# A change to a kernel

A Trainium2 kernel in raw Bass. Each change is traced through the code before it is run; then its result is given, and at the end why.

## The inputs

From the reference program:

~~~python
kernel_name = 'mk_decoder_preln_d2_seqx_r8_6da7cf'
~~~

The reference program's inputs, by name, type and shape:

~~~text
x: float32 [16, 128, 128]
ctx_1024: float32 [16, 128, 128]
L0_attn_mask: bool [256, 256]
L0_attn_Wq: float32 [128, 128]
L0_attn_Wk: float32 [128, 128]
L0_attn_Wv: float32 [128, 128]
L0_attn_Wout: float32 [128, 128]
L0_xattn_w_out: float32 [128, 128]
L0_xattn_b_out: float32 [128]
L0_ffn_W_exp: float32 [128, 512]
L0_ffn_b_exp: float32 [512]
L0_ffn_up_weights: float32 [9, 256, 2, 2]
L0_ffn_up_bias: float32 [512]
L0_ffn_down_weights: float32 [9, 256, 2, 2]
L0_ffn_W_con: float32 [512, 128]
L0_ffn_b_con: float32 [128]
L0_ffn_down_bias: float32 [128]
L1_attn_W_Q: float32 [512, 128]
L1_attn_W_K: float32 [512, 128]
L1_attn_W_V: float32 [512, 128]
L1_attn_W_g_w: float32 [512, 128]
L1_attn_W_g_b: float32 [512]
L1_attn_W_O: float32 [128, 512]
L1_attn_decay_log: float32 [8]
L1_xattn_Wq: float32 [128, 128]
L1_xattn_bq: float32 [128]
L1_xattn_Wk: float32 [128, 128]
L1_xattn_bk: float32 [128]
L1_xattn_Wv: float32 [128, 128]
L1_xattn_bv: float32 [128]
L1_xattn_Wo: float32 [128, 128]
L1_xattn_bo: float32 [128]
L1_ffn_Wr: float32 [128, 8]
L1_ffn_br: float32 [8]
L1_ffn_W1: float32 [8, 128, 512]
L1_ffn_b1: float32 [8, 512]
L1_ffn_W2: float32 [8, 512, 128]
L1_ffn_b2: float32 [8, 128]
~~~

## The kernel

This version passes the check below. Parts that the changes do not touch are left out, as marked.

~~~python
import numpy as np
from contextlib import ExitStack
import concourse.bass as bass
from concourse import mybir
FP32 = mybir.dt.float32
BF16 = mybir.dt.bfloat16
I32 = mybir.dt.int32
U32 = mybir.dt.uint32
ALU = mybir.AluOpType
ACT = mybir.ActivationFunctionType
AX = mybir.AxisListType
B = 16
T = 128
D = 128
EPS = 1e-5
G, J = 4, 4
DH = D // (G * J)
EARLY, LATE = slice(0, 12), slice(12, B)
class Core:
    def __init__(self, nc, ctx):
        self.nc, self.ctx = nc, ctx
        self.x = self.sb("x", [T, B, D])
        self.stats = self.sb("stats", [T, B, 6])
        self.mean = self.sb("mean", [T, B, 1])
        self.rstd = self.sb("rstd", [T, B, 1])
        self.dev = self.sb("dev", [T, B])
        self.var = self.sb("var", [T, B])
# ... lines 28 to 32 left out
        self.bank = [ctx.enter_context(nc.psum_tensor(f"bank{i}", [128, 512], FP32)) for i in range(8)]
        self.layer_sems = []
    def sb(self, name, shape, dt=FP32):
        return self.ctx.enter_context(self.nc.sbuf_tensor(name, shape, dt))
# ... lines 37 to 39 left out
    def sems(self, layer, names):
        return [self.sem(f"{layer}_{n}") for n in names.split()]
# ... lines 42 to 51 left out
    st, mean, dev, var = core.stats[:, seqs, :], core.mean[:, seqs, 0], core.dev[:, seqs], core.var[:, seqs]
# ... lines 53 to 61 left out
def inverse_deviation(core, pool, seqs, s_var, s_rstd):
    pool.wait_ge(s_var, 6)
    pool.tensor_tensor(core.var[:, seqs], core.var[:, seqs], core.eps[:, seqs], ALU.add).then_inc(s_rstd, 1)
    pool.wait_ge(s_rstd, 1)
    pool.tensor_tensor(core.rstd[:, seqs, 0], core.var[:, seqs], core.neg_half[:, seqs], ALU.pow)\
        .then_inc(s_rstd, 1)
def normalise(core, dve, dst, b):
    return dve.tensor_scalar(dst, core.x[:, b, :], core.mean[:, b, :], core.rstd[:, b, :],
                             ALU.subtract, ALU.mult)
class AttnMem:
    def __init__(self, core, part):
        def sb(name, shape, dt=FP32):
            return part.enter_context(core.nc.sbuf_tensor(name, shape, dt))
# ... lines 75 to 90 left out
        self.wq, self.wk, self.wv = (sb(f"at_{w}", [D, D]) for w in ("wq", "wk", "wv"))
        self.ctx = sb("at_ctx", [T, B, D])
        self.bias = sb("at_bias", [T, D])
Q = 4
K_SLOTS = 3
GROUPS = B // Q
# ... lines 97 to 107 left out
     x_done, folded, bias_folded, bias_out, bias_back) = core.sems(
# ... lines 109 to 116 left out
    scale = float(DH) ** -0.5
# ... lines 118 to 302 left out
            def normalise(s):
                g, b = s // Q, s % B
                if s % Q == 0:
                    act.wait_ge(rstd, 3 * (g + 1))
                    if g >= 2:
                        act.wait_ge(x_res, g - 1)
                act.activation(m.n[:, g % 2, s % Q, :], core.x[:, b, :], ACT.Identity,
                               bias=m.shift[:, b:b + 1], scale=core.rstd[:, b, :]).then_inc(normed, 1)
# ... lines 311 to 400 left out
            def finish(s):
                b = s % B
                dve.wait_ge(mixed, s + 2)
                if s % Q == 0:
                    dve.wait_ge(x_res, s // Q + 1)
                dve.tensor_tensor(core.x[:, b, :], bank_o[:, 2 * T:3 * T], core.x[:, b, :], ALU.add)\
                    .then_inc(x_done, 1)
# ... lines 408 to 564 left out
class FoldMem:
    def __init__(self, core, part):
        sb = core.sb
        def sb_part(name, shape):
            return part.enter_context(core.nc.sbuf_tensor(name, shape, FP32))
# ... lines 570 to 574 left out
        self.out_bias = sb("fo_out_bias", [T, 2, D])
# ... lines 576 to 589 left out
def feed_forward(core, f):
    nc = core.nc
    (folded_turned, folded_copied, s_var, s_rstd, stat, next_var, next_rstd, normed, turned, n_copied, biased,
     up_done, gelu_done, down_done, x_done) = core.sems(
# ... lines 594 to 597 left out
    groups = B // Q
    with ExitStack() as ctx:
        def sb(name, shape):
            return ctx.enter_context(nc.sbuf_tensor(name, shape, FP32))
# ... lines 602 to 605 left out
        with nc.Block() as block:
            @block.vector
            def _(dve):
                def prepare(q):
                    for i in range(Q):
                        normalise(core, dve, n[:, i, :], Q * q + i).then_inc(normed, 1)
                    dve.wait_ge(turned, q + 1)
                    dve.tensor_copy(nT[:, :], bank_n[:, :]).then_inc(n_copied, 1)
                def finish(q):
# ... lines 615 to 635 left out
            def _(pool):
# ... lines 637 to 644 left out
            def _(act):
# ... lines 646 to 658 left out
            def _(pe):
# ... lines 660 to 706 left out
class LinMem:
    def __init__(self, core):
        sb = core.sb
        self.wq, self.wk, self.wv, self.wg = (sb(f"li_{w}", [D, C4 * 128]) for w in ("wq", "wk", "wv", "wg"))
        self.wo = sb("li_wo", [128, C4, D])
        self.gate_bias = sb("li_gate_bias", [128, C4])
        self.decay = sb("li_decay", [T, H4])
        self.gap = sb("li_gap", [T, T])
# ... lines 715 to 721 stand in the diff
     y_done, y_turned, gated, out_done, x_done) = core.sems(
        "li",
# ... lines 724 to 729 stand in the diff
    half = H4 // 2
# ... lines 731 to 739 stand in the diff
        exp_k, exp_q = sb("li_exp_k", [128, C4, T]), sb("li_exp_q", [128, C4, T])
        phi_k = sb("li_phi_k", [128, C4, T])
        phi_q = sb("li_phi_q", [128, C4, T])
        v = sb("li_v", [T, H4, V1])
        tanh = sb("li_tanh", [128, C4, T])
        am = sb("li_am", [T, H4, T])
# ... lines 746 to 755 stand in the diff
                    if not first:
                        dve.wait_ge(turned, b)
                    normalise(core, dve, n[:, :], b).then_inc(normed, 1)
# ... lines 759 to 766 left out
                def decay(b):
                    dve.wait_ge(a_done, b + 1)
                    for i in range(2):
                        dve.tensor_tensor(am[:, half * i:half * i + half, :],
                                          bank_a[i][:, :].rearrange("p (h t) -> p h t", h=half),
                                          m.mask[:, half * i:half * i + half, :], ALU.mult).then_inc(decayed, 1)
                def divide(b):
# ... lines 774 to 779 left out
                    dve.reciprocal(inv[:, :], den[:, :]).then_inc(inv_done, 1)
# ... lines 781 to 786 left out
                def gate(b):
                    dve.wait_ge(y_turned, b + 1)
                    dve.wait_ge(tanhed, b + 1)
                    dve.scalar_tensor_tensor(out=yT[:, :, :], in0=tanh[:, :, :], scalar=1.0,
                                             in1=by_chunk(bank_y[:, :]), op0=ALU.add, op1=ALU.mult)\
                        .then_inc(gated, 1)
                def finish(b):
                    dve.wait_ge(out_done, b + 1)
                    dve.tensor_tensor(core.x[:, b, :], bank_z[:, 0:D], core.x[:, b, :], ALU.add).then_inc(x_done, 1)
                    dve.wait_ge(x_done, b + 1)
                    dve.bn_stats(core.stats[:, b, :], core.x[:, b, :]).then_inc(stat, 1)
                def step(b, first=False, left=2):
# ... lines 799 to 808 left out
                    if left >= 1:
                        phi_q_of(b + 1)
                prepare(0, first=True)
                dve.memset(v[:, :, K4:V1], 1.0).then_inc(zeroed, 1)
                variance(core, dve, LATE, s_var)
                dve.wait_ge(s_rstd, 2)
                dve.wait_ge(zeroed, 1)
                phi_k_of(0)
                prepare(1)
                phi_q_of(0)
# ... lines 819 to 836 stand in the diff
                    act.wait_ge(turned, b + 1)
                    act.activation(nT[:, :], bank_v[:, 0:T], ACT.Copy).then_inc(n_copied, 1)
                def features(b):
                    for i, (proj, bank, clip, ex) in enumerate(((k_proj, bank_k, clip_k, exp_k),
                                                                (q_proj, bank_q, clip_q, exp_q))):
                        act.wait_ge(proj, b + 1)
                        act.activation(clip[:, :, :], by_chunk(bank[:, :]), ACT.Relu, scale=-1.0)\
                            .then_inc(clipped, 1)
                        act.wait_ge(clipped, 2 * b + i + 1)
                        act.activation(ex[:, :, :], clip[:, :, :], ACT.Exp, scale=-1.0).then_inc(raised, 1)
                def values(b, first=False):
                    act.wait_ge(v_proj, b + 1)
                    if first:
                        act.wait_ge(zeroed, 1)
                    act.activation(v[:, :, 0:K4], bank_v[:, :].rearrange("p (h w) -> p h w", h=H4), ACT.Copy)\
                        .then_inc(v_copied, 1)
                def gates(b, first=False):
                    act.wait_ge(gate_proj, b + 1)
                    if not first:
                        act.wait_ge(gated, b)
                    for c in range(C4):
                        ins = act.activation(tanh[:, c, :], bank_g[:, c * T:(c + 1) * T], ACT.Tanh,
                                             bias=m.gate_bias[:, c:c + 1], scale=0.5)
# ... lines 860 to 862 left out
                values(0, first=True)
                turn(1)
                gates(0, first=True)
                with act.Fori(1, B - 1) as b:
                    features(b)
                    values(b)
                    turn(b + 1)
                    gates(b)
# ... lines 871 to 876 stand in the diff
                    pe.wait_ge(v_copied, b)
                    pe.wait_ge(normed, b + 1)
                    pe.transpose(bank_v[:, 0:T], n[:, :], core.ident[:, :]).then_inc(turned, 1)
                def project(b, w, bank, proj):
                    for c in range(C4):
                        mm = pe.matmul(bank[:, c * T:(c + 1) * T], w[:, c * 128:(c + 1) * 128], nT[:, :],
                                       start=True, stop=True)
                    mm.then_inc(proj, 1)
# ... lines 885 to 888 left out
                def project_v(b):
                    pe.matmul(bank_v[:, :], nT[:, :], m.wv[:, :], start=True, stop=True).then_inc(v_proj, 1)
# ... lines 891 to 894 left out
                def attend(b):
# ... lines 896 to 902 left out
                def numerator(b, first=False):
# ... lines 904 to 913 left out
                def turn_y(b):
                    pe.wait_ge(y_done, 2 * b + 2)
                    for c in range(C4):
                        mm = pe.transpose(bank_y[:, c * T:(c + 1) * T],
                                          y[:, 2 * c:2 * c + 2, :].rearrange("p h w -> p (h w)"), core.ident[:, :])
                    mm.then_inc(y_turned, 1)
                def out(b):
                    pe.wait_ge(gated, b + 1)
                    for c in range(C4):
                        mm = pe.matmul(bank_z[:, 0:D], yT[:, c, :], m.wo[:, c, :],
                                       start=(c == 0), stop=(c == C4 - 1))
                    mm.then_inc(out_done, 1)
# ... lines 926 to 938 left out
                pe.wait_ge(m.loaded, 80)
                pe.wait_ge(normed, 1)
# ... lines 941 to 943 left out
                project_g(0, first=True)
                turn(1)
                step(0, first=True)
# ... lines 947 to 1202 stand in the diff
                        pe.wait_ge(zc_copied, b)
                    pe.wait_ge(ctx_loaded[g % 2], 16 * (g // 2 + 1))
# ... lines 1205 to 1236 stand in the diff
                    mm = pe.transpose(core.bank[4][:, i * 128:(i + 1) * 128], pick[:, i, 0, :], core.ident[:, :])
                mm.then_inc(k_turned, 1)
                pe.wait_ge(k_copied, 1)
                for r, k in enumerate((CAS, SAC)):
                    pe.matmul(core.bank[5 + r][:, 0:BH], dft[:, k, :], kern_t[:, :], start=True, stop=True)\
                        .then_inc(k_spec, 1)
# ... lines 1243 to 1265 stand in the diff
CAP = -(-12 * B * T // (10 * E6))
REST = CAP - 256
# ... lines 1268 to 1282 left out
class RouteMem:
    def __init__(self, core):
        sb = core.sb
        self.wr, self.br = sb("ro_wr", [D, E6]), sb("ro_br", [T, E6])
        self.iota = sb("ro_iota", [T, E6])
# ... lines 1288 to 1297 left out
        self.loaded, = core.sems("rc", "loaded")
    def load(self, sp, a):
        for dst, src in ((self.wr, a["L1_ffn_Wr"]), (self.br, a["L1_ffn_br"].partition_broadcast(T)),
                         (self.iota, a["c_expert"].partition_broadcast(T)),
                         (self.same, a["c_same"]), (self.earlier, a["c_earlier"]), (self.lanes, a["c_iota"]),
                         (self.lane, a["c_lane"]), (self.place, a["c_place"]),
                         (self.kinds, a["c_kinds"].partition_broadcast(T)), (self.spare, a["c_spare"])):
# ... lines 1305 to 1310 left out
def experts(core, m, a, out):
    nc = core.nc
    groups = B // Q
# ... lines 1314 to 1316 left out
    wr, br, iota, trial_bits, same, earlier, lanes, lane, place, kinds, spare, b1, b2 = (
# ... lines 1318 to 1321 left out
     warmed, w_in0, w_in1, x_part, x_done, x_out) = core.sems(
# ... lines 1323 to 1344 left out
    with ExitStack() as ctx:
        def sb(name, shape, dt=FP32):
            return ctx.enter_context(nc.sbuf_tensor(name, shape, dt))
# ... lines 1348 to 1351 left out
        pick = [sb(f"mo_pick{k}", [T, B, E6]) for k in range(2)]
# ... lines 1353 to 1386 left out
        def fetch(eng, g):
            seqs = slice(Q * g, Q * g + Q)
# ... lines 1389 to 1393 left out
        with nc.Block() as block:
# ... lines 1395 to 1599 left out
            def _(dve):
# ... lines 1601 to 1606 left out
                def prepare(g):
                    for b in range(Q * g, Q * g + Q):
                        normalise(core, dve, n[:, b, 0:D], b).then_inc(normed, 1)
# ... lines 1610 to 1642 left out
                scaled = done(dve.tensor_tensor(ex[:, :, :], ex[:, :, :], per_token(tot[:, :]), ALU.mult))
# ... lines 1644 to 1650 left out
                for i in range(ROUNDS):
# ... lines 1652 to 1655 left out
                    for seqs in PIECES:
                        count = seqs.stop - seqs.start
# ... lines 1658 to 1663 left out
                    last = done(dve.scalar_tensor_tensor(
# ... lines 1665 to 1709 left out
                def mark(e):
                    if e >= 2:
                        dve.wait_ge(mapped, e - 1)
                    for k in range(2):
                        seqs = slice(B // 2 * k, B // 2 * k + B // 2)
# ... lines 1715 to 1717 left out
                def index(e):
                    pair, odd = divmod(e, 2)
# ... lines 1720 to 1731 left out
                def gate(e):
# ... lines 1733 to 1749 left out
                for g in range(groups):
                    seqs = slice(Q * g, Q * g + Q)
# ... lines 1752 to 1755 left out
                    dve.tensor_tensor(core.x[:, seqs, :], core.x[:, seqs, :], got[:, 1, seqs, :], ALU.add)\
                        .then_inc(x_done, 1)
def decoder(nc, a, out):
    with ExitStack() as ctx:
        core = Core(nc, ctx)
        lin = LinMem(core)
        with ExitStack() as part:
            f = FoldMem(core, part)
            m = AttnMem(core, part)
            attention(core, m, f, lin, a)
# ... lines 1766 to 1774 stand in the diff
    c = {"c_ident": np.eye(128, dtype=np.float32)}
    c["c_mask_j"] = (p[:, None] // DH % J == np.arange(J)).astype(np.float32)
# ... lines 1777 to 1781 left out
    c["c_dft"] = np.concatenate([cos, sin, cos + sin, cos - sin], axis=1).astype(np.float32)
    c["c_iota"] = np.tile(p.astype(np.float32), (128, 1))
    c["c_expert"] = (np.arange(E6) - E6).astype(np.float32)
    row = p % E6
    odd = row % 2
# ... lines 1787 to 1807 left out
        for _ in range(n):
# ... lines 1809 to 1821 left out
        for _ in range(k):
# ... lines 1823 to 1860 left out
~~~

## The check

Each version is built for the chip and then run in the instruction-level simulator with its race detector on. The run must end, and the outputs must be finite and agree with the reference within bounds. A version can fail by a data race, a semaphore race, a deadlock, NaN or inf, wrong values, a read of memory that it has not written, or a refusal by the build. The simulator fills memory that was never written with NaN and refuses most reads of bytes that still belong to an earlier tile.

## Change 1, to the kernel above

~~~diff
--- before.py
+++ after.py
@@ -715,7 +715,48 @@
         self.tri = sb("li_tri", [T, T])
         self.mask = sb("li_mask", [T, H4, T])
         self.loaded = core.keep_sem("li_loaded")
-def linear_attention(core, m, au, a):
+NH5 = 16
+D5 = D // NH5
+TOP = 4
+COS, SIN, CAS, SAC = range(4)
+BH = B * NH5
+HALVES = BH // 128
+class AutoMem:
+    def __init__(self, core):
+        sb = core.sb
+        self.dft = sb("au_dft", [T, 4, T])
+        self.inv = sb("au_inv", [T, T])
+        self.wq, self.wk, self.wv, self.wo = (sb(f"au_{w}", [D, D]) for w in ("wq", "wk", "wv", "wo"))
+        self.bias = [sb(f"au_bias_{w}", [T, Q, D]) for w in ("q", "k", "v")]
+        self.out_bias = sb("au_out_bias", [T, D])
+        self.iota = sb("au_iota", [128, T])
+        self.ctx = sb("au_ctx", [T, 2, Q, D])
+        self.loaded, self.zeroed, self.scaled = core.sems("ac", "loaded zeroed scaled")
+        self.ctx_loaded = core.sems("ac", "ctx_loaded0 ctx_loaded1")
+    def load_ctx(self, sp, a, g):
+        sp.dma_start(self.ctx[:, g % 2, :, :], a["ctx_1024"][Q * g:Q * g + Q].rearrange("b t d -> t b d"))\
+            .then_inc(self.ctx_loaded[g % 2], 16)
+    def load(self, sp, a):
+        sp.dma_start(self.dft[:, :, :], a["c_dft"].rearrange("p (k t) -> p k t", k=4)).then_inc(self.loaded, 16)
+        for dst, src in ((self.wq, "auto_WqT"), (self.wk, "auto_WkT"), (self.wv, "auto_WvT"), (self.wo, "auto_WoT"),
+                         (self.iota, "c_iota")):
+            sp.dma_start(dst[:, :], a[src]).then_inc(self.loaded, 16)
+        sp.dma_start(self.out_bias[:, :], a["L1_xattn_bo"].partition_broadcast(T)).then_inc(self.loaded, 16)
+        self.load_ctx(sp, a, 0)
+        self.load_ctx(sp, a, 1)
+        sp.wait_ge(self.zeroed, 3)
+        for dst, src in zip(self.bias, ("L1_xattn_bq", "L1_xattn_bk", "L1_xattn_bv")):
+            for i in range(Q):
+                sp.dma_start(dst[0:1, i, :], a[src].unsqueeze(0)).then_inc(self.loaded, 16)
+    def make_constants(self, pool):
+        for t in self.bias:
+            pool.memset(t[:, :, :], 0.0).then_inc(self.zeroed, 1)
+        pool.wait_ge(self.loaded, 16 * (7 + 3 * Q))
+        for t in self.bias:
+            pool.tensor_scalar(t[0:1, :, :], t[0:1, :, :], float(T), None, ALU.mult).then_inc(self.scaled, 1)
+        pool.tensor_scalar(self.inv[:, :], self.dft[:, CAS, :], 1.0 / T, None, ALU.mult).then_inc(self.scaled, 1)
+        pool.wait_ge(self.scaled, 4)
+def linear_and_correlation(core, m, au, ro, a):
     nc = core.nc
     (s_var, s_rstd, stat, next_var, next_rstd, normed, turned, n_copied, k_proj, q_proj, gate_proj, v_proj,
      clipped, raised, tanhed, v_copied, zeroed, phi_done, a_done, decayed, num_done, den_done, inv_done,
@@ -724,6 +765,16 @@
         "var rstd stat next_var next_rstd normed turned n_copied k_proj q_proj gate_proj v_proj clipped "
         "raised tanhed v_copied zeroed phi_done a_done decayed num_done den_done inv_done y_done y_turned "
         "gated out_done x_done")
+    (au_var, au_rstd, au_stat, ro_var, ro_rstd, au_normed, q_turned, c_turned, zq_copied, zc_copied, projected,
+     spectra, odd_done, even_done, diff_done, summed, corr_done, corr_copied, top, idx, coded, w_sum, w_exp,
+     kernels, k_turned, k_copied, k_spec, k_spec_copied, biased, y_cos_done, y_sin_done, conv_done, o_done,
+     o_copied, wo_done, au_x_done) = core.sems(
+        "au",
+        "var rstd stat ro_var ro_rstd normed q_turned c_turned zq_copied zc_copied projected spectra "
+        "odd_done even_done diff_done summed corr_done corr_copied top idx coded w_sum w_exp kernels "
+        "k_turned k_copied k_spec k_spec_copied biased y_cos_done y_sin_done conv_done o_done o_copied "
+        "wo_done x_done")
+    groups = B // Q
     bank_q, bank_k, bank_g, bank_v = core.bank[0:4]
     bank_a, bank_num = core.bank[4:6], core.bank[6:8]
     bank_y, bank_z = core.bank[6:8]
@@ -731,9 +782,15 @@
     V1 = K4 + 1
     def by_chunk(ap):
         return ap.rearrange("p (c t) -> p c t", c=C4)
+    dft, inv_dft, wq, wk, wv, wo, iota, cx = au.dft, au.inv, au.wq, au.wk, au.wv, au.wo, au.iota, au.ctx
+    bias, out_bias, ctx_loaded = au.bias, au.out_bias, au.ctx_loaded
+    bank_zq, bank_zc = core.bank[0:2]
+    bank_qc, bank_qs, bank_ke, bank_ko, bank_vc, bank_vs = core.bank[2:8]
+    def four(ap):
+        return ap.rearrange("p (i d) -> p i d", i=Q)
     with ExitStack() as ctx:
-        def sb(name, shape):
-            return ctx.enter_context(nc.sbuf_tensor(name, shape, FP32))
+        def sb(name, shape, dt=FP32):
+            return ctx.enter_context(nc.sbuf_tensor(name, shape, dt))
         n = sb("li_n", [T, D])
         nT = sb("li_nT", [D, T])
         clip_k, clip_q = sb("li_clip_k", [128, C4, T]), sb("li_clip_q", [128, C4, T])
@@ -746,10 +803,39 @@
         den, inv = sb("li_den", [T, H4]), sb("li_inv", [T, H4])
         y = sb("li_y", [T, H4, K4])
         yT = sb("li_yT", [128, C4, T])
+        n_au = sb("au_n", [T, 2, Q, D])
+        zq = sb("au_zq", [D, 2, 2, T])
+        zc = sb("au_zc", [D, 2, 2, T])
+        q_cas, q_sac = sb("au_q_cas", [T, Q, D]), sb("au_q_sac", [T, Q, D])
+        k_even = sb("au_k_even", [T, Q, D])
+        even, odd = sb("au_even", [T, 2, Q, D]), sb("au_odd", [T, 2, Q, D])
+        v_cos, v_sin = sb("au_v_cos", [T, B, D]), sb("au_v_sin", [T, B, D])
+        spec = sb("au_spec", [T, B, NH5])
+        corr = sb("au_corr", [128, HALVES, T])
+        top_v = sb("au_top_v", [128, HALVES, 8])
+        top_i = sb("au_top_i", [128, HALVES, 8], U32)
+        lag = sb("au_lag", [128, HALVES, 8])
+        w, w_tot, w_inv = sb("au_w", [128, HALVES, TOP]), sb("au_w_tot", [128, HALVES]), sb("au_w_inv", [128, HALVES])
+        pick = sb("au_pick", [128, HALVES, TOP, T])
+        kern_t = sb("au_kern_t", [T, BH])
+        k_sp = sb("au_k_sp", [T, 2, B, NH5])
+        y_cos, y_sin = sb("au_y", [T, B, D]), sb("au_y_sin", [T, B, D])
+        oT = sb("au_oT", [D, 2, T])
+        def by_head(eng, y_cos, v, r, g, done):
+            seqs = slice(Q * g, Q * g + Q)
+            k = k_sp[:, r, seqs, :].rearrange("p b h -> p (b h)").unsqueeze(2).to_broadcast([T, Q * NH5, D5])
+            eng.tensor_tensor(y_cos[:, seqs, :].rearrange("p i (h d) -> p (i h) d", d=D5),
+                              v[:, seqs, :].rearrange("p i (h d) -> p (i h) d", d=D5), k, ALU.mult)\
+                .then_inc(done, 1)
         with nc.Block() as block:
             @block.sync
             def _(sp):
                 au.load(sp, a)
+                ro.load(sp, a)
+                for g in range(2, groups):
+                    sp.wait_ge(c_turned, Q * (g - 1))
+                    au.load_ctx(sp, a, g)
+                sp.wait_ge(ro.loaded, 16 * 13)
             @block.vector
             def _(dve):
                 def prepare(b, first=False):
@@ -819,18 +905,126 @@
                 step(0, first=True)
                 with dve.Fori(1, B - 2) as b:
                     step(b)
+                dve.wait_ge(stat, EARLY.stop)
+                variance(core, dve, EARLY, next_var)
                 step(B - 2, left=1)
-                variance(core, dve, EARLY, next_var)
-                step(B - 1, left=0)
+                def au_prepare(g, par):
+                    for i in range(Q):
+                        normalise(core, dve, n_au[:, par, i, :], Q * g + i).then_inc(au_normed, 1)
+                def correlate(g, par):
+                    dve.wait_ge(projected, Q * (g + 1))
+                    for dst, bank, b in ((q_cas[:, :, :], bank_qc, bias[0]), (k_even[:, :, :], bank_ke, bias[1]),
+                                         (q_sac[:, :, :], bank_qs, bias[0])):
+                        dve.tensor_tensor(dst, four(bank[:, :]), b[:, :, :], ALU.add).then_inc(spectra, 1)
+                    dve.wait_ge(spectra, 5 * g + 3)
+                    dve.tensor_tensor(odd[:, par, :, :], four(bank_ko[:, :]), q_sac[:, :, :], ALU.mult)\
+                        .then_inc(odd_done, 1)
+                    dve.tensor_tensor(v_cos[:, Q * g:Q * g + Q, :], four(bank_vc[:, :]), bias[2][:, :, :], ALU.add)\
+                        .then_inc(spectra, 1)
+                    dve.tensor_copy(v_sin[:, Q * g:Q * g + Q, :], four(bank_vs[:, :])).then_inc(spectra, 1)
+                def head_sums(g, par):
+                    dve.wait_ge(diff_done, g + 1)
+                    dve.tensor_reduce(spec[:, bass.ds(Q * g, Q), :],
+                                      even[:, par, :, :].rearrange("p i (h d) -> p i h d", d=D5), AX.X, ALU.add)\
+                        .then_inc(summed, 1)
+                dve.wait_ge(next_rstd, 2)
+                gate(B - 2)
+                decay(B - 1)
+                finish(B - 2)
+                au_prepare(0, 0)
+                divide(B - 1)
                 gate(B - 1)
                 finish(B - 1)
                 dve.wait_ge(stat, B)
+                variance(core, dve, LATE, au_var)
+                au_prepare(1, 1)
+                dve.wait_ge(au_rstd, 2)
+                for g in range(groups):
+                    correlate(g, g % 2)
+                    if g + 2 < groups:
+                        dve.wait_ge(q_turned, Q * (g + 1))
+                        au_prepare(g + 2, g % 2)
+                    head_sums(g, g % 2)
+                for i in range(HALVES):
+                    dve.wait_ge(corr_copied, i + 1)
+                    dve.max(top_v[:, i, :], corr[:, i, :]).then_inc(top, 1)
+                dve.wait_ge(top, HALVES)
+                for i in range(HALVES):
+                    dve.max_index(top_i[:, i, :], top_v[:, i, :], corr[:, i, :]).then_inc(idx, 1)
+                dve.tensor_tensor(w[:, :, :], top_v[:, :, 0:TOP], top_v[:, :, 0:1].to_broadcast([128, HALVES, TOP]),
+                                  ALU.subtract).then_inc(coded, 1)
+                dve.wait_ge(idx, HALVES)
+                dve.tensor_copy(lag[:, :, :], top_i[:, :, :]).then_inc(coded, 1)
+                dve.wait_ge(w_exp, 1)
+                dve.tensor_reduce(w_tot[:, :], w[:, :, :], AX.X, ALU.add).then_inc(w_sum, 1)
+                dve.wait_ge(w_sum, 1)
+                dve.reciprocal(w_inv[:, :], w_tot[:, :]).then_inc(w_sum, 1)
+                dve.wait_ge(w_sum, 2)
+                dve.tensor_tensor(w[:, :, :], w[:, :, :], w_inv[:, :].unsqueeze(2).to_broadcast([128, HALVES, TOP]),
+                                  ALU.mult).then_inc(w_sum, 1)
+                dve.wait_ge(w_sum, 3)
+                dve.wait_ge(coded, 2)
+                for i in range(HALVES):
+                    for k in range(TOP):
+                        dve.tensor_scalar(pick[:, i, k, :], iota[:, :], lag[:, i, k:k + 1], w[:, i, k:k + 1],
+                                          ALU.is_equal, ALU.mult).then_inc(kernels, 1)
+                count = HALVES * TOP
+                for step in (2, 1):
+                    dve.wait_ge(kernels, count)
+                    dve.tensor_tensor(pick[:, :, 0:step, :], pick[:, :, 0:step, :], pick[:, :, step:2 * step, :],
+                                      ALU.add).then_inc(kernels, 1)
+                    count += 1
+                def convolve(g):
+                    seqs = slice(Q * g, Q * g + Q)
+                    dve.wait_ge(y_cos_done, g + 1)
+                    dve.wait_ge(y_sin_done, g + 1)
+                    dve.tensor_tensor(y_cos[:, seqs, :], y_cos[:, seqs, :], y_sin[:, seqs, :], ALU.add)\
+                        .then_inc(conv_done, 1)
+                def au_finish(g):
+                    dve.wait_ge(wo_done, Q * (g + 1))
+                    dve.tensor_tensor(core.x[:, Q * g:Q * g + Q, :], four(core.bank[2 + g % 2][:, :]),
+                                      core.x[:, Q * g:Q * g + Q, :], ALU.add).then_inc(au_x_done, 1)
+                    dve.wait_ge(au_x_done, g + 1)
+                    for b in range(Q * g, Q * g + Q):
+                        dve.bn_stats(core.stats[:, b, :], core.x[:, b, :]).then_inc(au_stat, 1)
+                dve.wait_ge(k_spec_copied, 2)
+                dve.wait_ge(biased, B)
+                by_head(dve, y_cos, v_cos, 0, 0, y_cos_done)
+                for g in range(1, groups):
+                    by_head(dve, y_cos, v_cos, 0, g, y_cos_done)
+                    convolve(g - 1)
+                convolve(groups - 1)
+                for g in range(groups):
+                    if g == groups - 1:
+                        dve.wait_ge(au_stat, EARLY.stop)
+                        variance(core, dve, EARLY, ro_var)
+                    au_finish(g)
+                dve.wait_ge(au_stat, B)
             @block.gpsimd
             def _(pool):
                 inverse_deviation(core, pool, LATE, s_var, s_rstd)
                 au.make_constants(pool)
                 inverse_deviation(core, pool, EARLY, next_var, next_rstd)
-                pool.wait_ge(next_rstd, 2)
+                inverse_deviation(core, pool, LATE, au_var, au_rstd)
+                for g in range(groups):
+                    par = g % 2
+                    pool.wait_ge(spectra, 5 * g + 2)
+                    if g >= 2:
+                        pool.wait_ge(summed, g - 1)
+                    pool.tensor_tensor(even[:, par, :, :], q_cas[:, :, :], k_even[:, :, :], ALU.mult)\
+                        .then_inc(even_done, 1)
+                    pool.wait_ge(odd_done, g + 1)
+                    pool.wait_ge(even_done, g + 1)
+                    pool.tensor_tensor(even[:, par, :, :], even[:, par, :, :], odd[:, par, :, :], ALU.subtract)\
+                        .then_inc(diff_done, 1)
+                pool.wait_ge(au_normed, B)
+                with pool.Fori(0, B) as b:
+                    pool.tensor_tensor(core.x[:, b, :], core.x[:, b, :], out_bias[:, :], ALU.add).then_inc(biased, 1)
+                pool.wait_ge(k_spec_copied, 2)
+                for g in range(groups):
+                    by_head(pool, y_sin, v_sin, 1, g, y_sin_done)
+                inverse_deviation(core, pool, EARLY, ro_var, ro_rstd)
+                pool.wait_ge(ro_rstd, 2)
             @block.scalar
             def _(act):
                 def turn(b):
@@ -871,6 +1065,42 @@
                 features(B - 1)
                 values(B - 1)
                 gates(B - 1)
+                def copy_transforms(b, par, reused=True):
+                    act.wait_ge(q_turned, b + 1)
+                    if reused:
+                        act.wait_ge(projected, b - 1)
+                    act.activation(zq[:, par, :, :], bank_zq[:, 0:2 * T].rearrange("p (k t) -> p k t", k=2),
+                                   ACT.Copy).then_inc(zq_copied, 1)
+                    act.wait_ge(c_turned, b + 1)
+                    act.activation(zc[:, par, :, :], bank_zc[:, 0:2 * T].rearrange("p (k t) -> p k t", k=2),
+                                   ACT.Copy).then_inc(zc_copied, 1)
+                for par in range(2):
+                    copy_transforms(par, par, reused=False)
+                with act.Fori(1, B // 2) as i:
+                    for par in range(2):
+                        copy_transforms(2 * i + par, par)
+                for i in range(HALVES):
+                    act.wait_ge(corr_done, i + 1)
+                    act.activation(corr[:, i, :], core.bank[i][:, 0:T], ACT.Copy, scale=1.0 / D5)\
+                        .then_inc(corr_copied, 1)
+                act.wait_ge(coded, 1)
+                act.activation(w[:, :, :], w[:, :, :], ACT.Exp).then_inc(w_exp, 1)
+                act.wait_ge(k_turned, 1)
+                act.activation(kern_t[:, :], core.bank[4][:, 0:BH], ACT.Copy).then_inc(k_copied, 1)
+                for r in range(2):
+                    act.wait_ge(k_spec, r + 1)
+                    act.activation(k_sp[:, r, :, :], core.bank[5 + r][:, 0:BH].rearrange("p (b h) -> p b h", b=B),
+                                   ACT.Copy).then_inc(k_spec_copied, 1)
+                def copy_o(b, par, reused=True):
+                    act.wait_ge(o_done, b + 1)
+                    if reused:
+                        act.wait_ge(wo_done, b - 1)
+                    act.activation(oT[:, par, :], core.bank[par][:, 0:T], ACT.Copy).then_inc(o_copied, 1)
+                for par in range(2):
+                    copy_o(par, par, reused=False)
+                with act.Fori(1, B // 2) as i:
+                    for par in range(2):
+                        copy_o(2 * i + par, par)
             @block.tensor
             def _(pe):
                 def turn(b):
@@ -947,256 +1177,12 @@
                 with pe.Fori(1, B - 2) as b:
                     step(b)
                 step(B - 2, left=1)
-                step(B - 1, left=0)
-                out(B - 1)
-NH5 = 16
-D5 = D // NH5
-TOP = 4
-COS, SIN, CAS, SAC = range(4)
-BH = B * NH5
-HALVES = BH // 128
-class AutoMem:
-    def __init__(self, core):
-        sb = core.sb
-        self.dft = sb("au_dft", [T, 4, T])
-        self.inv = sb("au_inv", [T, T])
-        self.wq, self.wk, self.wv, self.wo = (sb(f"au_{w}", [D, D]) for w in ("wq", "wk", "wv", "wo"))
-        self.bias = [sb(f"au_bias_{w}", [T, Q, D]) for w in ("q", "k", "v")]
-        self.out_bias = sb("au_out_bias", [T, D])
-        self.iota = sb("au_iota", [128, T])
-        self.ctx = sb("au_ctx", [T, 2, Q, D])
-        self.loaded, self.zeroed, self.scaled = core.sems("ac", "loaded zeroed scaled")
-        self.ctx_loaded = core.sems("ac", "ctx_loaded0 ctx_loaded1")
-    def load_ctx(self, sp, a, g):
-        sp.dma_start(self.ctx[:, g % 2, :, :], a["ctx_1024"][Q * g:Q * g + Q].rearrange("b t d -> t b d"))\
-            .then_inc(self.ctx_loaded[g % 2], 16)
-    def load(self, sp, a):
-        sp.dma_start(self.dft[:, :, :], a["c_dft"].rearrange("p (k t) -> p k t", k=4)).then_inc(self.loaded, 16)
-        for dst, src in ((self.wq, "auto_WqT"), (self.wk, "auto_WkT"), (self.wv, "auto_WvT"), (self.wo, "auto_WoT"),
-                         (self.iota, "c_iota")):
-            sp.dma_start(dst[:, :], a[src]).then_inc(self.loaded, 16)
-        sp.dma_start(self.out_bias[:, :], a["L1_xattn_bo"].partition_broadcast(T)).then_inc(self.loaded, 16)
-        self.load_ctx(sp, a, 0)
-        self.load_ctx(sp, a, 1)
-        sp.wait_ge(self.zeroed, 3)
-        for dst, src in zip(self.bias, ("L1_xattn_bq", "L1_xattn_bk", "L1_xattn_bv")):
-            for i in range(Q):
-                sp.dma_start(dst[0:1, i, :], a[src].unsqueeze(0)).then_inc(self.loaded, 16)
-    def make_constants(self, pool):
-        for t in self.bias:
-            pool.memset(t[:, :, :], 0.0).then_inc(self.zeroed, 1)
-        pool.wait_ge(self.loaded, 16 * (7 + 3 * Q))
-        for t in self.bias:
-            pool.tensor_scalar(t[0:1, :, :], t[0:1, :, :], float(T), None, ALU.mult).then_inc(self.scaled, 1)
-        pool.tensor_scalar(self.inv[:, :], self.dft[:, CAS, :], 1.0 / T, None, ALU.mult).then_inc(self.scaled, 1)
-        pool.wait_ge(self.scaled, 4)
-def autocorrelation(core, m, ro, a):
-    nc = core.nc
-    groups = B // Q
-    (s_var, s_rstd, stat, next_var, next_rstd, normed, q_turned, c_turned, zq_copied, zc_copied, projected,
-     spectra, odd_done, even_done, diff_done, summed, corr_done, corr_copied, top, idx, coded, w_sum, w_exp,
-     kernels, k_turned, k_copied, k_spec, k_spec_copied, biased, y_cos_done, y_sin_done, y_done, o_done,
-     o_copied, out_done, x_done) = core.sems(
-        "au",
-        "var rstd stat next_var next_rstd normed q_turned c_turned zq_copied zc_copied projected spectra "
-        "odd_done even_done diff_done summed corr_done corr_copied top idx coded w_sum w_exp kernels "
-        "k_turned k_copied k_spec k_spec_copied biased y_cos_done y_sin_done y_done o_done o_copied "
-        "out_done x_done")
-    dft, inv, wq, wk, wv, wo, iota, cx = m.dft, m.inv, m.wq, m.wk, m.wv, m.wo, m.iota, m.ctx
-    bias, out_bias, ctx_loaded = m.bias, m.out_bias, m.ctx_loaded
-    bank_zq, bank_zc = core.bank[0:2]
-    bank_qc, bank_qs, bank_ke, bank_ko, bank_vc, bank_vs = core.bank[2:8]
-    def four(ap):
-        return ap.rearrange("p (i d) -> p i d", i=Q)
-    with ExitStack() as ctx:
-        def sb(name, shape, dt=FP32):
-            return ctx.enter_context(nc.sbuf_tensor(name, shape, dt))
-        n = sb("au_n", [T, 2, Q, D])
-        zq = sb("au_zq", [D, 2, 2, T])
-        zc = sb("au_zc", [D, 2, 2, T])
-        q_cas, q_sac = sb("au_q_cas", [T, Q, D]), sb("au_q_sac", [T, Q, D])
-        k_even = sb("au_k_even", [T, Q, D])
-        even, odd = sb("au_even", [T, 2, Q, D]), sb("au_odd", [T, 2, Q, D])
-        v_cos, v_sin = sb("au_v_cos", [T, B, D]), sb("au_v_sin", [T, B, D])
-        spec = sb("au_spec", [T, B, NH5])
-        corr = sb("au_corr", [128, HALVES, T])
-        top_v = sb("au_top_v", [128, HALVES, 8])
-        top_i = sb("au_top_i", [128, HALVES, 8], U32)
-        lag = sb("au_lag", [128, HALVES, 8])
-        w, w_tot, w_inv = sb("au_w", [128, HALVES, TOP]), sb("au_w_tot", [128, HALVES]), sb("au_w_inv", [128, HALVES])
-        pick = sb("au_pick", [128, HALVES, TOP, T])
-        kern_t = sb("au_kern_t", [T, BH])
-        k_sp = sb("au_k_sp", [T, 2, B, NH5])
-        y, y_sin = sb("au_y", [T, B, D]), sb("au_y_sin", [T, B, D])
-        oT = sb("au_oT", [D, 2, T])
-        def by_head(eng, y, v, r, g, done):
-            seqs = slice(Q * g, Q * g + Q)
-            k = k_sp[:, r, seqs, :].rearrange("p b h -> p (b h)").unsqueeze(2).to_broadcast([T, Q * NH5, D5])
-            eng.tensor_tensor(y[:, seqs, :].rearrange("p i (h d) -> p (i h) d", d=D5),
-                              v[:, seqs, :].rearrange("p i (h d) -> p (i h) d", d=D5), k, ALU.mult)\
-                .then_inc(done, 1)
-        with nc.Block() as block:
-            @block.sync
-            def _(sp):
-                ro.load(sp, a)
-                for g in range(2, groups):
-                    sp.wait_ge(c_turned, Q * (g - 1))
-                    m.load_ctx(sp, a, g)
-                sp.wait_ge(ro.loaded, 16 * 13)
-            @block.vector
-            def _(dve):
-                def prepare(g, par):
-                    for i in range(Q):
-                        normalise(core, dve, n[:, par, i, :], Q * g + i).then_inc(normed, 1)
-                def correlate(g, par):
-                    dve.wait_ge(projected, Q * (g + 1))
-                    for dst, bank, b in ((q_cas[:, :, :], bank_qc, bias[0]), (k_even[:, :, :], bank_ke, bias[1]),
-                                         (q_sac[:, :, :], bank_qs, bias[0])):
-                        dve.tensor_tensor(dst, four(bank[:, :]), b[:, :, :], ALU.add).then_inc(spectra, 1)
-                    dve.wait_ge(spectra, 5 * g + 3)
-                    dve.tensor_tensor(odd[:, par, :, :], four(bank_ko[:, :]), q_sac[:, :, :], ALU.mult)\
-                        .then_inc(odd_done, 1)
-                    dve.tensor_tensor(v_cos[:, Q * g:Q * g + Q, :], four(bank_vc[:, :]), bias[2][:, :, :], ALU.add)\
-                        .then_inc(spectra, 1)
-                    dve.tensor_copy(v_sin[:, Q * g:Q * g + Q, :], four(bank_vs[:, :])).then_inc(spectra, 1)
-                def head_sums(g, par):
-                    dve.wait_ge(diff_done, g + 1)
-                    dve.tensor_reduce(spec[:, bass.ds(Q * g, Q), :],
-                                      even[:, par, :, :].rearrange("p i (h d) -> p i h d", d=D5), AX.X, ALU.add)\
-                        .then_inc(summed, 1)
-                prepare(0, 0)
-                prepare(1, 1)
-                variance(core, dve, LATE, s_var)
-                dve.wait_ge(s_rstd, 2)
-                for g in range(groups):
-                    correlate(g, g % 2)
-                    if g + 2 < groups:
-                        dve.wait_ge(q_turned, Q * (g + 1))
-                        prepare(g + 2, g % 2)
-                    head_sums(g, g % 2)
-                for i in range(HALVES):
-                    dve.wait_ge(corr_copied, i + 1)
-                    dve.max(top_v[:, i, :], corr[:, i, :]).then_inc(top, 1)
-                dve.wait_ge(top, HALVES)
-                for i in range(HALVES):
-                    dve.max_index(top_i[:, i, :], top_v[:, i, :], corr[:, i, :]).then_inc(idx, 1)
-                dve.tensor_tensor(w[:, :, :], top_v[:, :, 0:TOP], top_v[:, :, 0:1].to_broadcast([128, HALVES, TOP]),
-                                  ALU.subtract).then_inc(coded, 1)
-                dve.wait_ge(idx, HALVES)
-                dve.tensor_copy(lag[:, :, :], top_i[:, :, :]).then_inc(coded, 1)
-                dve.wait_ge(w_exp, 1)
-                dve.tensor_reduce(w_tot[:, :], w[:, :, :], AX.X, ALU.add).then_inc(w_sum, 1)
-                dve.wait_ge(w_sum, 1)
-                dve.reciprocal(w_inv[:, :], w_tot[:, :]).then_inc(w_sum, 1)
-                dve.wait_ge(w_sum, 2)
-                dve.tensor_tensor(w[:, :, :], w[:, :, :], w_inv[:, :].unsqueeze(2).to_broadcast([128, HALVES, TOP]),
-                                  ALU.mult).then_inc(w_sum, 1)
-                dve.wait_ge(w_sum, 3)
-                dve.wait_ge(coded, 2)
-                for i in range(HALVES):
-                    for k in range(TOP):
-                        dve.tensor_scalar(pick[:, i, k, :], iota[:, :], lag[:, i, k:k + 1], w[:, i, k:k + 1],
-                                          ALU.is_equal, ALU.mult).then_inc(kernels, 1)
-                count = HALVES * TOP
-                for step in (2, 1):
-                    dve.wait_ge(kernels, count)
-                    dve.tensor_tensor(pick[:, :, 0:step, :], pick[:, :, 0:step, :], pick[:, :, step:2 * step, :],
-                                      ALU.add).then_inc(kernels, 1)
-                    count += 1
-                def convolve(g):
-                    seqs = slice(Q * g, Q * g + Q)
-                    dve.wait_ge(y_cos_done, g + 1)
-                    dve.wait_ge(y_sin_done, g + 1)
-                    dve.tensor_tensor(y[:, seqs, :], y[:, seqs, :], y_sin[:, seqs, :], ALU.add)\
-                        .then_inc(y_done, 1)
-                def finish(g):
-                    dve.wait_ge(out_done, Q * (g + 1))
-                    dve.tensor_tensor(core.x[:, Q * g:Q * g + Q, :], four(core.bank[2 + g % 2][:, :]),
-                                      core.x[:, Q * g:Q * g + Q, :], ALU.add).then_inc(x_done, 1)
-                    dve.wait_ge(x_done, g + 1)
-                    for b in range(Q * g, Q * g + Q):
-                        dve.bn_stats(core.stats[:, b, :], core.x[:, b, :]).then_inc(stat, 1)
-                dve.wait_ge(k_spec_copied, 2)
-                dve.wait_ge(biased, B)
-                by_head(dve, y, v_cos, 0, 0, y_cos_done)
-                for g in range(1, groups):
-                    by_head(dve, y, v_cos, 0, g, y_cos_done)
-                    convolve(g - 1)
-                convolve(groups - 1)
-                for g in range(groups):
-                    if g == groups - 1:
-                        dve.wait_ge(stat, EARLY.stop)
-                        variance(core, dve, EARLY, next_var)
-                    finish(g)
-                dve.wait_ge(stat, B)
-            @block.gpsimd
-            def _(pool):
-                inverse_deviation(core, pool, LATE, s_var, s_rstd)
-                for g in range(groups):
-                    par = g % 2
-                    pool.wait_ge(spectra, 5 * g + 2)
-                    if g >= 2:
-                        pool.wait_ge(summed, g - 1)
-                    pool.tensor_tensor(even[:, par, :, :], q_cas[:, :, :], k_even[:, :, :], ALU.mult)\
-                        .then_inc(even_done, 1)
-                    pool.wait_ge(odd_done, g + 1)
-                    pool.wait_ge(even_done, g + 1)
-                    pool.tensor_tensor(even[:, par, :, :], even[:, par, :, :], odd[:, par, :, :], ALU.subtract)\
-                        .then_inc(diff_done, 1)
-                pool.wait_ge(normed, B)
-                with pool.Fori(0, B) as b:
-                    pool.tensor_tensor(core.x[:, b, :], core.x[:, b, :], out_bias[:, :], ALU.add).then_inc(biased, 1)
-                pool.wait_ge(k_spec_copied, 2)
-                for g in range(groups):
-                    by_head(pool, y_sin, v_sin, 1, g, y_sin_done)
-                inverse_deviation(core, pool, EARLY, next_var, next_rstd)
-                pool.wait_ge(next_rstd, 2)
-            @block.scalar
-            def _(act):
-                def copy_transforms(b, par, reused=True):
-                    act.wait_ge(q_turned, b + 1)
-                    if reused:
-                        act.wait_ge(projected, b - 1)
-                    act.activation(zq[:, par, :, :], bank_zq[:, 0:2 * T].rearrange("p (k t) -> p k t", k=2),
-                                   ACT.Copy).then_inc(zq_copied, 1)
-                    act.wait_ge(c_turned, b + 1)
-                    act.activation(zc[:, par, :, :], bank_zc[:, 0:2 * T].rearrange("p (k t) -> p k t", k=2),
-                                   ACT.Copy).then_inc(zc_copied, 1)
-                for par in range(2):
-                    copy_transforms(par, par, reused=False)
-                with act.Fori(1, B // 2) as i:
-                    for par in range(2):
-                        copy_transforms(2 * i + par, par)
-                for i in range(HALVES):
-                    act.wait_ge(corr_done, i + 1)
-                    act.activation(corr[:, i, :], core.bank[i][:, 0:T], ACT.Copy, scale=1.0 / D5)\
-                        .then_inc(corr_copied, 1)
-                act.wait_ge(coded, 1)
-                act.activation(w[:, :, :], w[:, :, :], ACT.Exp).then_inc(w_exp, 1)
-                act.wait_ge(k_turned, 1)
-                act.activation(kern_t[:, :], core.bank[4][:, 0:BH], ACT.Copy).then_inc(k_copied, 1)
-                for r in range(2):
-                    act.wait_ge(k_spec, r + 1)
-                    act.activation(k_sp[:, r, :, :], core.bank[5 + r][:, 0:BH].rearrange("p (b h) -> p b h", b=B),
-                                   ACT.Copy).then_inc(k_spec_copied, 1)
-                def copy_o(b, par, reused=True):
-                    act.wait_ge(o_done, b + 1)
-                    if reused:
-                        act.wait_ge(out_done, b - 1)
-                    act.activation(oT[:, par, :], core.bank[par][:, 0:T], ACT.Copy).then_inc(o_copied, 1)
-                for par in range(2):
-                    copy_o(par, par, reused=False)
-                with act.Fori(1, B // 2) as i:
-                    for par in range(2):
-                        copy_o(2 * i + par, par)
-            @block.tensor
-            def _(pe):
                 def transform(b):
                     g, i = b // Q, b % Q
                     if b >= 1:
                         pe.wait_ge(zq_copied, b)
-                    pe.wait_ge(normed, b + 1)
-                    pe.matmul(bank_zq[:, 0:2 * T], n[:, g % 2, i, :],
+                    pe.wait_ge(au_normed, b + 1)
+                    pe.matmul(bank_zq[:, 0:2 * T], n_au[:, g % 2, i, :],
                               dft[:, CAS:SAC + 1, :].rearrange("p k t -> p (k t)"), start=True, stop=True)\
                         .then_inc(q_turned, 1)
                     if b >= 1:
@@ -1205,32 +1191,48 @@
                     pe.matmul(bank_zc[:, 0:2 * T], cx[:, g % 2, i, :],
                               dft[:, COS:SIN + 1, :].rearrange("p k t -> p (k t)"),
                               start=True, stop=True).then_inc(c_turned, 1)
-                def project(b):
+                def project(b, first, last):
                     g, i = b // Q, b % Q
                     cols = slice(i * D, (i + 1) * D)
-                    pe.wait_ge(zq_copied, b + 1)
-                    pe.wait_ge(zc_copied, b + 1)
+                    if first == 0:
+                        pe.wait_ge(zq_copied, b + 1)
+                        pe.wait_ge(zc_copied, b + 1)
                     for bank, z, wgt, reader, place in (
                             (bank_qc, zq[:, b % 2, 0, :], wq, spectra, 5 * g - 4),
                             (bank_ke, zc[:, b % 2, COS, :], wk, spectra, 5 * g - 3),
                             (bank_qs, zq[:, b % 2, 1, :], wq, spectra, 5 * g - 2),
                             (bank_ko, zc[:, b % 2, SIN, :], wk, odd_done, g),
                             (bank_vc, zc[:, b % 2, COS, :], wv, spectra, 5 * g - 1),
-                            (bank_vs, zc[:, b % 2, SIN, :], wv, spectra, 5 * g)):
+                            (bank_vs, zc[:, b % 2, SIN, :], wv, spectra, 5 * g))[first:last]:
                         if i == 0 and g >= 1:
                             pe.wait_ge(reader, place)
                         mm = pe.matmul(bank[:, cols], z, wgt[:, :], start=True, stop=True)
-                    mm.then_inc(projected, 1)
+                    if last == 6:
+                        mm.then_inc(projected, 1)
+                attend(B - 1)
                 transform(0)
-                for b in range(B):
+                out(B - 2)
+                numerator(B - 1)
+                project(0, 0, 4)
+                turn_y(B - 1)
+                transform(1)
+                pe.wait_ge(zq_copied, 2)
+                out(B - 1)
+                project(1, 0, 4)
+                pe.wait_ge(gated, B)
+                pe.wait_ge(x_done, B)
+                project(0, 4, 6)
+                transform(2)
+                project(1, 4, 6)
+                for b in range(2, B):
                     if b + 1 < B:
                         transform(b + 1)
-                    project(b)
+                    project(b, 0, 6)
                 for i in range(HALVES):
                     seqs = B // HALVES
                     pe.wait_ge(summed, groups // HALVES * (i + 1))
                     pe.matmul(core.bank[i][:, 0:T],
-                              spec[:, seqs * i:seqs * (i + 1), :].rearrange("p b h -> p (b h)"), inv[:, :],
+                              spec[:, seqs * i:seqs * (i + 1), :].rearrange("p b h -> p (b h)"), inv_dft[:, :],
                               start=True, stop=True).then_inc(corr_done, 1)
                 pe.wait_ge(kernels, HALVES * TOP + 2)
                 for i in range(HALVES):
@@ -1243,23 +1245,23 @@
                 def inverse(b):
                     g, i = b // Q, b % Q
                     if i == 0:
-                        pe.wait_ge(y_done, g + 1)
+                        pe.wait_ge(conv_done, g + 1)
                     if b >= 2:
                         pe.wait_ge(o_copied, b - 1)
-                    pe.matmul(core.bank[b % 2][:, 0:T], y[:, b, :], inv[:, :], start=True, stop=True)\
+                    pe.matmul(core.bank[b % 2][:, 0:T], y_cos[:, b, :], inv_dft[:, :], start=True, stop=True)\
                         .then_inc(o_done, 1)
-                def out(b):
+                def wo_out(b):
                     g, i = b // Q, b % Q
                     pe.wait_ge(o_copied, b + 1)
                     if i == 0 and g >= 2:
-                        pe.wait_ge(x_done, g - 1)
+                        pe.wait_ge(au_x_done, g - 1)
                     pe.matmul(core.bank[2 + g % 2][:, i * D:(i + 1) * D], oT[:, b % 2, :], wo[:, :],
-                              start=True, stop=True).then_inc(out_done, 1)
+                              start=True, stop=True).then_inc(wo_done, 1)
                 inverse(0)
                 for b in range(B):
                     if b + 1 < B:
                         inverse(b + 1)
-                    out(b)
+                    wo_out(b)
 E6 = 8
 H6 = 512
 CH6 = H6 // 128
@@ -1766,9 +1768,8 @@
         core.free_semaphores()
         feed_forward(core, f)
         au = AutoMem(core)
-        linear_attention(core, lin, au, a)
         ro = RouteMem(core)
-        autocorrelation(core, au, ro, a)
+        linear_and_correlation(core, lin, au, ro, a)
         experts(core, ro, a, out)
 def _constants():
     p = np.arange(128)
~~~

### Trace

1. The hunks in the diff's order.
 - `linear_attention` becomes `linear_and_correlation`; `AutoMem` moves up unaltered.
 - A second semaphore set is added under prefix "au"; `next_var`/`next_rstd` become `ro_var`/`ro_rstd`, and `au_var`, `au_rstd` are new.
 - Bank aliases are added: `bank_zq, bank_zc` = banks 0, 1; `bank_qc..bank_vs` = banks 2 to 7, beside q, k, g, v = 0 to 3, a = 4, 5, num = 6, 7, y = 6, z = 7.
 - All correlation buffers (`n_au`, `zq`, `y_cos`, ...) live together with the `li_` buffers.
 - SP: `au.load`, then `ro.load`, then the two later ctx loads.
 - DVE: `step(B - 1, left=0)` is unrolled by hand with `au_prepare(0, 0)` inside; the correlation code follows.
 - Pool: three `inverse_deviation` calls for LATE, EARLY, LATE, then the correlation code.
 - ACT: `copy_transforms` and the rest follow `gates(B - 1)`.
 - PE: `step(B - 1, left=0)` and `out(B - 1)` are unrolled with `transform` and split `project` calls between them.
 - `decoder` allocates `RouteMem` before the merged call.

2. SP queue. `au.load` waits `zeroed >= 3`; pool raises it in `make_constants` after the LATE `inverse_deviation`, whose `s_var` comes from DVE before its main loop. `ro.load` then follows. The ctx loads wait `c_turned >= 4` and `>= 8`, raised by PE in `transform`, and `load_ctx(2)` reuses slot 0 after four transforms have read it. `loaded` reaches 16·(7+12) = 304, the pool's wait. Nothing ahead of these depends on a ctx load of g >= 2, so the SP order closes.

3. EARLY statistics on DVE. `dve.wait_ge(stat, EARLY.stop)` needs 12. If `step(b)` finishes sequence b-1, as the removed ending `step(B - 1)`, `gate(B - 1)`, `finish(B - 1)` implies, then the loop's last trip is step(13), `finish(12)`, and stat reaches 13. `variance` on EARLY then feeds pool's `next_var`, and pool answers with `next_rstd` 2. Pool's preceding `make_constants` waits only for DMAs and its own work. `dve.wait_ge(next_rstd, 2)` is therefore met.

4. Can the overwrite of EARLY `rstd` hurt linear normalisation still pending? `prepare` runs up to two sequences ahead, so by step(13) sequence 15 is prepared and no EARLY sequence is left. The added wait before `au_prepare(0, 0)` also orders the new `rstd` before its read. LATE is redone after `stat >= B`, and `au_prepare(1, 1)` covers sequences 4 to 7, which are EARLY. Closed by those two waits.

5. Banks 0 and 1 at `transform(0)`. Their earlier readers are ACT's `features(B - 1)` and DVE's phi work. `attend(B - 1)` precedes on PE and consumes phi; its waits are among the lines left out. Banks 2 and 3 in `project(0, 0, 4)` are covered by `zq_copied >= 1`, since that copy follows `gates(B - 1)` and `values(B - 1)` on ACT, and the Trainium skill, under PSUM, calls the ScalarE queue strict FIFO. Banks 6 and 7 are guarded in print by `pe.wait_ge(gated, B)` and `pe.wait_ge(x_done, B)` before `project(0, 4, 6)`.

6. The interlock of the two unrolled tails needs running by hand. PE after `step(B - 2, left=1)`:
 - `attend(B - 1)`,
 - `transform(0)`,
 - `out(B - 2)`,
 - `numerator(B - 1)`, and so on.

 DVE after `step(B - 2, left=1)`:
 - `dve.wait_ge(next_rstd, 2)`,
 - `gate(B - 2)`,
 - `decay(B - 1)`,
 - `finish(B - 2)`,
 - `au_prepare(0, 0)`,
 - `divide(B - 1)`.

 Question: can `transform(0)` start before `out(B - 2)` is issued?

7. What `transform(0)` waits for: with b = 0 the `zq_copied` wait is skipped, and `pe.wait_ge(au_normed, b + 1)` asks for au_normed >= 1. The only increments of `au_normed` are in `au_prepare`: `normalise(core, dve, n_au[:, par, i, :], Q * g + i).then_inc(au_normed, 1)`. Its first call is `au_prepare(0, 0)`, behind `finish(B - 2)` on the same queue.

8. What `finish(B - 2)` waits for: `dve.wait_ge(out_done, b + 1)` with b = 14, so out_done >= 15. `out(b)` increments `out_done` once, on the last matmul. How many `out` calls precede `transform(0)`? The body of PE's `step` is left out, but the removed ending was `step(B - 1, left=0)` then `out(B - 1)`, so `step(b)` issues `out(b - 1)`, and step(0, first=True) issues none. The new tail names `out(B - 2)` and `out(B - 1)` itself, which agrees. Steps 1 to 14 thus issue out(0) to out(13): out_done = 14. The fifteenth increment is from the printed `out(B - 2)`, after `transform(0)`.

9. Could out(14) have been issued inside step(14)? That `out` waits `gated >= 15`, and the fifteenth `gated` is DVE's `gate(B - 2)`, printed after DVE's `step(B - 2)`. A call in step(14) would also make the explicit `out(B - 2)` a duplicate and the total 17 against sixteen sequences. The count of 14 stands.

10. Does DVE really reach that wait? `gate(14)` needs y_turned >= 15, from `turn_y(14)` in PE's step, and tanhed >= 15 from ACT. `decay(15)` needs a_done >= 16, from `attend(B - 1)`, ahead of `transform(0)`. Both are met, and DVE then stops at out_done >= 15 with the value 14. PE stands at au_normed >= 1 with the value 0. Each instruction stream is in order at its waits, so neither passes: PE's `out(14)` is behind its wait and DVE's `au_prepare(0, 0)` is behind its own. No other engine increments either semaphore.

11. Remaining engines. ACT's `copy_transforms(0)` waits q_turned >= 1, which `transform(0)` would raise; SP waits c_turned >= 4; pool waits au_var. All stay blocked behind the same cycle and none can break it.

12. Later places, briefly. The split `project(0, 4, 6)` and `project(1, 4, 6)` read zq/zc slots 0 and 1. `copy_transforms(2)` overwrites slot 0 only after projected >= 1, raised by the call with `last == 6`. `transform(2)` precedes `project(1, 4, 6)` but waits zq_copied >= 2, already met. The matmul with `inv_dft` uses the right array, as DVE's `inv` is now the linear reciprocal. The space total cannot be formed, as buffers are left out.

13. Weighing: the cycle PE `transform(0)` -> DVE `au_prepare(0, 0)` -> DVE `finish(B - 2)` -> PE `out(B - 2)` depends on no timing and closes on every schedule. No earlier fault was found before that point. The forecast is that the run stops in a deadlock at the end of the linear part.

Verdict before the run: it deadlocks (chance of passing: 3 in 100).

### Result

The version deadlocked.

~~~text
DeadlockException: Deadlock detected!
simulate(): machine quiescent with 47 timeline(s) still parked — deadlock:
  core 0 I-4326: parked on SemWait { wait: SyncWait { sync_type: semaphore, id: 157, ant_name: Some("au_c_turned"), wait_mode: sem_ge_imm, wait_value: Some(4), wait_reg: None }, receive_overhead_ns: 0 }
  core 0 I-4477: parked on SemWait { wait: SyncWait { sync_type: semaphore, id: 148, ant_name: Some("li_out_done"), wait_mode: sem_ge_imm, wait_value: Some(15), wait_reg: None }, receive_overhead_ns: 7 }
  core 0 I-4669: parked on SemWait { wait: SyncWait { sync_type: semaphore, id: 150, ant_name: Some("au_var"), wait_mode: sem_ge_imm, wait_value: Some(6), wait_reg: None }, receive_overhead_ns: 35 }
[cut]
~~~

## Trying a fix

Step 8 found this: `li_out_done` at 15 is DVE's `finish(B - 2)`. `au_c_turned` at 4 (SP) and `au_var` at 6 (pool) are step 11's followers; PE's entry is cut off. Issuing `out(B - 2)` before `transform(0)` breaks the cycle and keeps DVE's order.

~~~diff
--- before.py
+++ after.py
@@ -1211,6 +1211,6 @@
                         mm.then_inc(projected, 1)
                 attend(B - 1)
+                out(B - 2)
                 transform(0)
-                out(B - 2)
                 numerator(B - 1)
                 project(0, 0, 4)
~~~

With `out(B - 2)` first, the fifteenth `out_done` needs only `gate(B - 2)`, so `finish(B - 2)` and `au_prepare(0, 0)` follow. `transform(1)` and `transform(2)` need `au_normed` 2 and 3, from the same call. No count or space changes. The constants are ordered through `next_rstd`. What remains is a bank race in the newly reached tail, where the waits of `attend` and `numerator` are left out; this looks unlikely. Chance of passing: 86 in 100.

The patched version passed the check.

The run confirms that issuing `out(B - 2)` first opens the cycle and that the tail behind it runs clean; the patched version was not run on a chip. The patch cures the fault. It gives up `transform(0)` ahead of PE's wait for `gated`. Moving `au_prepare(0, 0)` ahead of `finish(B - 2)` on DVE would also open the cycle. "Needs only `gate(B - 2)`" is false: `attend(B - 1)` also stands ahead on PE.

## Why change 1 failed

The rule that decides the case is that a wait holds back everything behind it on its own engine. The code does not state it; the parked waits and the repair agree with it. The Trainium skill, under debugging hangs, names unsatisfiable semaphore waits as a cause, so a chip would hang too (not run). Before the change the correlation stood in a later block, after the last `out` of the linear part.

The trace in hindsight. Steps 7 to 10 decided it, with step 6 asking the question, and they hold. The message confirms DVE's wait and, through SP and the pool, two of step 11's three parked waits.

Two details are false, neither of them on the deciding path. Step 1 calls `au_var` and `au_rstd` new, but they are the old `s_var` and `s_rstd` of the "au" set under new Python names. Step 12 says that `project(0, 4, 6)` and `project(1, 4, 6)` read zq and zc, but entries 4 and 5 take only zc. Step 5 leaves banks 4 and 5 of `project(0, 0, 4)` unexamined.

Steps 3, 4, 5, 8 and 10 rest partly on the left-out bodies of `step` and `attend`. The parked 15 supports step 8's inference. The patched version's run bears out the later placement that steps 5 and 12 judged, in the simulator only and with `transform(0)` one call later.

To carry over. When two pipelines are interleaved by hand on several in-order queues, list each engine's order at the seam and, for every new or moved wait, check that its increment is not queued behind a wait that the waiting engine feeds later, directly or through other engines.
